# Aggregation phase: fewer PSUM accumulators, with the node-index row and per-edge scales held in PSUM

A Trainium2 kernel in raw Bass, reviewed for correctness before it was run.

## The reference

~~~python
import numpy as np
import jax
import jax.numpy as jnp
def _softmax(x, axis=-1):
    return jax.nn.softmax(x, axis=axis)
def _gelu(x):
    return jax.nn.gelu(x, approximate=True)
def _silu(x):
    return jax.nn.silu(x)
def _sigmoid(x):
    return jax.nn.sigmoid(x)
def _layernorm(x, axis=-1, eps=1e-05):
    m = jnp.mean(x, axis=axis, keepdims=True)
    v = jnp.var(x, axis=axis, keepdims=True)
    return (x - m) / jnp.sqrt(v + eps)
def _scatter_add(tgt, idx, src, axis=0):
    return tgt.at[idx].add(src)
def _segment_sum(src, seg, n):
    return jax.ops.segment_sum(src, seg, n)
kernel_name = 'mk_gnn_resnorm_d4_gnn_r8_16e9f8'
def setup_inputs(seed: int=0):
    np.random.seed(seed)
    _w = jnp.asarray
    def _rec_inputs():
        import jax
        import jax.numpy as jnp
        _gk = jax.random.key(seed)
        x = -0.0003713 + 1 * jax.random.normal(jax.random.fold_in(_gk, 1), (6250, 256), jnp.float32)
        src = jax.random.randint(jax.random.fold_in(_gk, 2), (100000,), 0, 6250, jnp.int32)
        dst = jnp.minimum((6250 * jax.random.uniform(jax.random.fold_in(_gk, 3), (100000,)) ** 2.0).astype(jnp.int32), 49999)
        _o = jnp.argsort(dst, stable=True)
        src = src[_o]
        dst = dst[_o]
        edge_attr3_1x1 = jax.random.uniform(jax.random.fold_in(_gk, 13), (100000, 1, 1), jnp.float32, 0.0, 0.999998)
        edge_weight = jax.random.uniform(jax.random.fold_in(_gk, 15), (100000,), jnp.float32, 0.0, 1)
        return (x, src, dst, edge_attr3_1x1, edge_weight)
    x, src, dst, edge_attr3_1x1, edge_weight = _rec_inputs()
    def _L0_gnn_setup():
        import jax, jax.numpy as jnp
        import numpy as np
        N, E = (6250, 100000)
        NFEAT, NHID, NCLASS, HEADS = (256, 256, 64, 4)
        NEG_SLOPE = 0.2
        def gat_conv(x, src, dst, W, a_src, a_dst, b):
            H, C = a_src.shape
            h = (x @ W).reshape(-1, H, C)
            alpha_s = jnp.einsum('nhc,hc->nh', h, a_src)
            alpha_d = jnp.einsum('nhc,hc->nh', h, a_dst)
            e = jax.nn.leaky_relu(alpha_s[src] + alpha_d[dst], NEG_SLOPE)
            m = jax.ops.segment_max(e, dst, num_segments=N)
            ex = jnp.exp(e - m[dst])
            s = jax.ops.segment_sum(ex, dst, num_segments=N)
            alpha = ex / (s[dst] + 1e-16)
            out = jax.ops.segment_sum(h[src] * alpha[:, :, None], dst, num_segments=N)
            return out.reshape(-1, H * C) + b
        key = jax.random.key(seed)
        ks = jax.random.split(key, 12)
        glorot = lambda k, shape: jax.random.normal(k, shape, jnp.float32) * jnp.sqrt(2.0 / (shape[0] + shape[-1]))
        x = jax.random.normal(ks[0], (N, NFEAT), jnp.float32)
        edge_index = jax.random.randint(ks[1], (2, E), 0, N, jnp.int64)
        W1 = glorot(ks[2], (NFEAT, HEADS * NCLASS))
        att_src1 = glorot(ks[3], (HEADS, NCLASS))
        att_dst1 = glorot(ks[4], (HEADS, NCLASS))
        b1 = jnp.zeros((HEADS * NCLASS,), jnp.float32)
        W2 = glorot(ks[5], (NHID, HEADS * NCLASS))
        att_src2 = glorot(ks[6], (HEADS, NCLASS))
        att_dst2 = glorot(ks[7], (HEADS, NCLASS))
        b2 = jnp.zeros((HEADS * NCLASS,), jnp.float32)
        return {'x': x, 'edge_index': edge_index, 'W1': W1, 'att_src1': att_src1, 'att_dst1': att_dst1, 'b1': b1, 'W2': W2, 'att_src2': att_src2, 'att_dst2': att_dst2, 'b2': b2}
    _L0_gnn_all = _L0_gnn_setup()
    _L0_gnn_in = {k: v for k, v in _L0_gnn_all.items() if k in ('W1', 'att_src1', 'att_dst1', 'b1', 'W2', 'att_src2', 'att_dst2', 'b2')}
    del _L0_gnn_all
    def _L1_gnn_setup():
        import jax, jax.numpy as jnp
        import numpy as np
        N = 6250
        E = 100000
        D = 256
        H = 256
        def _graph_conv(x, src, dst, W_rel, b, W_root):
            agg = jax.ops.segment_sum(x[src], dst, num_segments=N)
            return agg @ W_rel + b + x @ W_root
        key = jax.random.key(seed)
        ks = jax.random.split(key, 11)
        def lin(k, fan_in, shape):
            s = 1.0 / np.sqrt(fan_in)
            return jax.random.uniform(k, shape, jnp.float32, -s, s)
        return {'x': jax.random.normal(ks[0], (N, D), jnp.float32), 'edge_index': jax.random.randint(ks[1], (2, E), 0, N, dtype=jnp.int64), 'W1_rel': lin(ks[2], D, (D, H)), 'b1': lin(ks[3], D, (H,)), 'W1_root': lin(ks[4], D, (D, H)), 'W2_rel': lin(ks[5], H, (H, H)), 'b2': lin(ks[6], H, (H,)), 'W2_root': lin(ks[7], H, (H, H)), 'W3_rel': lin(ks[8], H, (H, H)), 'b3': lin(ks[9], H, (H,)), 'W3_root': lin(ks[10], H, (H, H))}
    _L1_gnn_all = _L1_gnn_setup()
    _L1_gnn_in = {k: v for k, v in _L1_gnn_all.items() if k in ('W1_rel', 'b1', 'W1_root', 'W2_rel', 'b2', 'W2_root', 'W3_rel', 'b3', 'W3_root')}
    del _L1_gnn_all
    def _L2_gnn_setup():
        import jax, jax.numpy as jnp
        import numpy as np
        BN_EPS = 1e-05
        def _batchnorm(h, gamma, beta):
            mean = jnp.mean(h, axis=0, keepdims=True)
            var = jnp.var(h, axis=0, keepdims=True)
            return (h - mean) * jax.lax.rsqrt(var + BN_EPS) * gamma + beta
        key = jax.random.key(seed)
        ks = jax.random.split(key, 10)
        N, E, D = (12500, 400000, 256)
        x = jax.random.normal(ks[0], (N, D), dtype=jnp.float32)
        edge_src = jax.random.randint(ks[1], (E,), 0, N, dtype=jnp.int32)
        edge_dst = jax.random.randint(ks[2], (E,), 0, N, dtype=jnp.int32)
        edge_vals = jnp.ones((E,), dtype=jnp.float32)
        n_norm = jax.random.uniform(ks[3], (N, 1), dtype=jnp.float32)
        s = 1.0 / np.sqrt(D)
        w1 = jax.random.uniform(ks[4], (D, D), jnp.float32, -s, s)
        gamma1 = jnp.ones((D,), jnp.float32)
        beta1 = jnp.zeros((D,), jnp.float32)
        w2 = jax.random.uniform(ks[5], (D, D), jnp.float32, -s, s)
        eps_weight = jnp.zeros((1,), jnp.float32)
        gamma_h = jnp.ones((D,), jnp.float32)
        beta_h = jnp.zeros((D,), jnp.float32)
        return {'x': x, 'edge_src': edge_src, 'edge_dst': edge_dst, 'edge_vals': edge_vals, 'n_norm': n_norm, 'w1': w1, 'gamma1': gamma1, 'beta1': beta1, 'w2': w2, 'eps_weight': eps_weight, 'gamma_h': gamma_h, 'beta_h': beta_h}
    _L2_gnn_all = _L2_gnn_setup()
    _L2_gnn_in = {k: v for k, v in _L2_gnn_all.items() if k in ('w1', 'gamma1', 'beta1', 'w2', 'eps_weight', 'gamma_h', 'beta_h')}
    del _L2_gnn_all
    def _L3_gnn_setup():
        import jax, jax.numpy as jnp
        import numpy as np
        N, F_IN, H, OUT, E = (4000, 256, 4, 64, 64000)
        NEG_SLOPE = 0.2
        key = jax.random.key(seed)
        ks = jax.random.split(key, 7)
        return {'feat': jax.random.normal(ks[0], (N, F_IN), dtype=jnp.float32), 'dist': jax.random.uniform(ks[1], (E, 1, 1), dtype=jnp.float32), 'W': jax.random.normal(ks[2], (F_IN, H * OUT), dtype=jnp.float32) * (1.0 / np.sqrt(F_IN)), 'w_att_src': jax.random.normal(ks[3], (1, H, OUT), dtype=jnp.float32) * 0.1, 'w_att_dst': jax.random.normal(ks[4], (1, H, OUT), dtype=jnp.float32) * 0.1, 'src': jax.random.randint(ks[5], (E,), 0, N, dtype=jnp.int32), 'dst': jax.random.randint(ks[6], (E,), 0, N, dtype=jnp.int32)}
    _L3_gnn_all = _L3_gnn_setup()
    _L3_gnn_in = {k: v for k, v in _L3_gnn_all.items() if k in ('W', 'w_att_src', 'w_att_dst')}
    del _L3_gnn_all
    return {'x': x, 'src': src, 'dst': dst, 'edge_attr3_1x1': edge_attr3_1x1, 'edge_weight': edge_weight, 'L0_gnn_W1': _L0_gnn_in['W1'], 'L0_gnn_att_src1': _L0_gnn_in['att_src1'], 'L0_gnn_att_dst1': _L0_gnn_in['att_dst1'], 'L0_gnn_b1': _L0_gnn_in['b1'], 'L0_gnn_W2': _L0_gnn_in['W2'], 'L0_gnn_att_src2': _L0_gnn_in['att_src2'], 'L0_gnn_att_dst2': _L0_gnn_in['att_dst2'], 'L0_gnn_b2': _L0_gnn_in['b2'], 'L1_gnn_W1_rel': _L1_gnn_in['W1_rel'], 'L1_gnn_b1': _L1_gnn_in['b1'], 'L1_gnn_W1_root': _L1_gnn_in['W1_root'], 'L1_gnn_W2_rel': _L1_gnn_in['W2_rel'], 'L1_gnn_b2': _L1_gnn_in['b2'], 'L1_gnn_W2_root': _L1_gnn_in['W2_root'], 'L1_gnn_W3_rel': _L1_gnn_in['W3_rel'], 'L1_gnn_b3': _L1_gnn_in['b3'], 'L1_gnn_W3_root': _L1_gnn_in['W3_root'], 'L2_gnn_w1': _L2_gnn_in['w1'], 'L2_gnn_gamma1': _L2_gnn_in['gamma1'], 'L2_gnn_beta1': _L2_gnn_in['beta1'], 'L2_gnn_w2': _L2_gnn_in['w2'], 'L2_gnn_eps_weight': _L2_gnn_in['eps_weight'], 'L2_gnn_gamma_h': _L2_gnn_in['gamma_h'], 'L2_gnn_beta_h': _L2_gnn_in['beta_h'], 'L3_gnn_W': _L3_gnn_in['W'], 'L3_gnn_w_att_src': _L3_gnn_in['w_att_src'], 'L3_gnn_w_att_dst': _L3_gnn_in['w_att_dst']}
def reference(x, src, dst, edge_attr3_1x1, edge_weight, L0_gnn_W1, L0_gnn_att_src1, L0_gnn_att_dst1, L0_gnn_b1, L0_gnn_W2, L0_gnn_att_src2, L0_gnn_att_dst2, L0_gnn_b2, L1_gnn_W1_rel, L1_gnn_b1, L1_gnn_W1_root, L1_gnn_W2_rel, L1_gnn_b2, L1_gnn_W2_root, L1_gnn_W3_rel, L1_gnn_b3, L1_gnn_W3_root, L2_gnn_w1, L2_gnn_gamma1, L2_gnn_beta1, L2_gnn_w2, L2_gnn_eps_weight, L2_gnn_gamma_h, L2_gnn_beta_h, L3_gnn_W, L3_gnn_w_att_src, L3_gnn_w_att_dst):
    import jax
    import jax.numpy as jnp
    def _L0_gnn_ref(x, edge_index, W1, att_src1, att_dst1, b1, W2, att_src2, att_dst2, b2):
        import jax, jax.numpy as jnp
        import numpy as np
        N, E = (6250, 100000)
        NFEAT, NHID, NCLASS, HEADS = (256, 256, 64, 4)
        NEG_SLOPE = 0.2
        def gat_conv(x, src, dst, W, a_src, a_dst, b):
            H, C = a_src.shape
            h = (x @ W).reshape(-1, H, C)
            alpha_s = jnp.einsum('nhc,hc->nh', h, a_src)
            alpha_d = jnp.einsum('nhc,hc->nh', h, a_dst)
            e = jax.nn.leaky_relu(alpha_s[src] + alpha_d[dst], NEG_SLOPE)
            m = jax.ops.segment_max(e, dst, num_segments=N)
            ex = jnp.exp(e - m[dst])
            s = jax.ops.segment_sum(ex, dst, num_segments=N)
            alpha = ex / (s[dst] + 1e-16)
            out = jax.ops.segment_sum(h[src] * alpha[:, :, None], dst, num_segments=N)
            return out.reshape(-1, H * C) + b
        loops = jnp.arange(N, dtype=edge_index.dtype)
        src = jnp.concatenate([edge_index[0], loops])
        dst = jnp.concatenate([edge_index[1], loops])
        x0 = jax.nn.relu(gat_conv(x, src, dst, W1, att_src1, att_dst1, b1))
        x2 = gat_conv(x0, src, dst, W2, att_src2, att_dst2, b2)
        return x2
    def _L1_gnn_ref(x, edge_index, W1_rel, b1, W1_root, W2_rel, b2, W2_root, W3_rel, b3, W3_root):
        import jax, jax.numpy as jnp
        import numpy as np
        N = 6250
        E = 100000
        D = 256
        H = 256
        def _graph_conv(x, src, dst, W_rel, b, W_root):
            agg = jax.ops.segment_sum(x[src], dst, num_segments=N)
            return agg @ W_rel + b + x @ W_root
        src, dst = (edge_index[0], edge_index[1])
        h = jax.nn.elu(_graph_conv(x, src, dst, W1_rel, b1, W1_root))
        h = jax.nn.elu(_graph_conv(h, src, dst, W2_rel, b2, W2_root))
        h = jax.nn.elu(_graph_conv(h, src, dst, W3_rel, b3, W3_root))
        return h
    def _L2_gnn_ref(x, edge_src, edge_dst, edge_vals, n_norm, w1, gamma1, beta1, w2, eps_weight, gamma_h, beta_h):
        import jax, jax.numpy as jnp
        import numpy as np
        BN_EPS = 1e-05
        def _batchnorm(h, gamma, beta):
            mean = jnp.mean(h, axis=0, keepdims=True)
            var = jnp.var(h, axis=0, keepdims=True)
            return (h - mean) * jax.lax.rsqrt(var + BN_EPS) * gamma + beta
        N = x.shape[0]
        msgs = edge_vals[:, None] * x[edge_src]
        agg = jax.ops.segment_sum(msgs, edge_dst, num_segments=N)
        y = agg + eps_weight * x
        h = jax.nn.relu(_batchnorm(y @ w1.T, gamma1, beta1))
        y = h @ w2.T
        y = y * n_norm
        y = _batchnorm(y, gamma_h, beta_h)
        y = jax.nn.relu(y)
        y = y + x
        return y
    def _L3_gnn_ref(feat, dist, W, w_att_src, w_att_dst, src, dst):
        import jax, jax.numpy as jnp
        import numpy as np
        N, F_IN, H, OUT, E = (4000, 256, 4, 64, 64000)
        NEG_SLOPE = 0.2
        n = feat.shape[0]
        ft = (feat @ W).reshape(n, H, OUT)
        e_src = jnp.sum(ft * w_att_src, axis=-1, keepdims=True)
        e_dst = jnp.sum(ft * w_att_dst, axis=-1, keepdims=True)
        e = e_src[src] + e_dst[dst]
        e = jnp.where(e >= 0, e, NEG_SLOPE * e)
        emax = jax.ops.segment_max(e, dst, num_segments=n)
        ex = jnp.exp(e - emax[dst])
        denom = jax.ops.segment_sum(ex, dst, num_segments=n)
        a = ex / denom[dst] * dist
        m = ft[src] * a
        out = jax.ops.segment_sum(m, dst, num_segments=n)
        return out.reshape(n, H * OUT)
    edge_index = jnp.stack([src, dst])
    deg = jnp.maximum(jax.ops.segment_sum(jnp.ones(dst.shape, jnp.float32), dst, num_segments=6250), 1.0)
    deg_isqrt = deg ** (-0.5)
    x = _layernorm(x + _L0_gnn_ref(x, edge_index, L0_gnn_W1, L0_gnn_att_src1, L0_gnn_att_dst1, L0_gnn_b1, L0_gnn_W2, L0_gnn_att_src2, L0_gnn_att_dst2, L0_gnn_b2), axis=-1)
    x = _layernorm(x + _L1_gnn_ref(x, edge_index, L1_gnn_W1_rel, L1_gnn_b1, L1_gnn_W1_root, L1_gnn_W2_rel, L1_gnn_b2, L1_gnn_W2_root, L1_gnn_W3_rel, L1_gnn_b3, L1_gnn_W3_root), axis=-1)
    x = _layernorm(x + _L2_gnn_ref(x, src, dst, edge_weight, deg_isqrt[:, None], L2_gnn_w1, L2_gnn_gamma1, L2_gnn_beta1, L2_gnn_w2, L2_gnn_eps_weight, L2_gnn_gamma_h, L2_gnn_beta_h), axis=-1)
    x = _layernorm(x + _L3_gnn_ref(x, edge_attr3_1x1, L3_gnn_W, L3_gnn_w_att_src, L3_gnn_w_att_dst, src, dst), axis=-1)
    return x
_drawn_inputs = setup_inputs
def setup_inputs(seed=0):
    import zlib
    import numpy as np
    out = dict(_drawn_inputs(seed))
    spreads = {'L0_gnn_b1': (0.0, 0.1),
     'L0_gnn_b2': (0.0, 0.1),
     'L2_gnn_gamma1': (1.0, 0.2),
     'L2_gnn_beta1': (0.0, 0.1),
     'L2_gnn_gamma_h': (1.0, 0.2),
     'L2_gnn_beta_h': (0.0, 0.1)}
    factors = {'L0_gnn_att_dst1': 9.987,
     'L0_gnn_att_dst2': 8.84,
     'L1_gnn_b2': 4.344,
     'L1_gnn_b3': 24.823,
     'L3_gnn_w_att_dst': 25.446,
     'L3_gnn_w_att_src': 3.848}
    for name, (base, spread) in spreads.items():
        noise = np.random.default_rng([zlib.crc32(name.encode()), seed]).standard_normal(out[name].shape)
        drawn = base * np.exp(spread * noise) if base else spread * noise
        out[name] = jnp.asarray(drawn.astype(out[name].dtype))
    for name, factor in factors.items():
        out[name] = (out[name] * factor).astype(out[name].dtype)
    return out
~~~

## The kernel before

This version passed the check below.

Parts that the change does not touch are left out, as marked.

~~~python
from contextlib import ExitStack
import concourse.bass as bass
from concourse import mybir
P = 128
N = 6250
E = 100000
D = 256
H = 4
C = D // H
NT = -(-N // P)
NTP = NT + NT % 2
NP = NTP * P
SP_, SC = 125, 800
U = 8
SLOTS = 4
BY_GATHER = 2
FAR = 2.0 ** 100
NCH = -(-(E // P + 1 + NT) // (U * SLOTS)) * U * SLOTS
EP = NCH * P
RUN = NCH // 32
RL = RUN * P
LOW, HIGH = 128, NT
RW = 4
MSG_ONE = D
MSG_P = D + 1
MSG_M = D + 1 + H
MSGW = D + 1 + 2 * H
NEG = -1.0e30
NO_NODE = -1.0
SLOPE = 0.2
EPS = 1e-5
ALU = mybir.AluOpType
ACT = mybir.ActivationFunctionType
AX = mybir.AxisListType
F32 = mybir.dt.float32
BF16 = mybir.dt.bfloat16
U16 = mybir.dt.uint16
I32 = mybir.dt.int32
assert E == SP_ * SC and NCH % (U * SLOTS) == 0 and NCH * P >= E + NT * (P - 1)
class Steps:
    def __init__(self, eng, sem):
        self.eng, self.sem, self.n = eng, sem, 0
    def __call__(self, ins):
        ins.then_inc(self.sem, 1)
        self.n += 1
        self.eng.wait_ge(self.sem, self.n)
def repeat_inner(ap, n):
    return ap.unsqueeze(2).to_broadcast([ap.shape[0], ap.shape[1], n])
def by_chunk(heads):
    return heads[:].rearrange("p h c -> p c h")
def pipeline(eng, *parts, slots=2):
    lags = [lag for _, lag in parts]
    peel = -(-(max(lags) + slots) // slots) * slots
    def step(n, r):
        for body, lag in parts:
            if not isinstance(n, int):
                body(n - lag if lag else n, (r - lag) % slots, False)
            elif 0 <= n - lag < NTP:
                body(n - lag, (n - lag) % slots, n - lag < slots)
    for n in range(peel):
        step(n, n % slots)
# ... lines 62 to 66 left out
def before(t, n):
    return isinstance(t, int) and t < n
def repeat_outer(ap, n):
    return ap.unsqueeze(1).to_broadcast([ap.shape[0], n, ap.shape[1]])
class Mem:
    def __init__(self, nc, ctx, phase):
        self.nc, self.ctx, self.phase, self.sems = nc, ctx, phase, []
    def sb(self, name, shape, dt=F32):
        return self.ctx.enter_context(self.nc.sbuf_tensor(f"{self.phase}_{name}", shape, dt))
    def ps(self, name, shape, dt=F32):
        return self.ctx.enter_context(self.nc.psum_tensor(f"{self.phase}_{name}", shape, dt))
    def sem(self, name):
        if not self.sems:
            self.ctx.callback(self.clear)
        self.sems.append(self.nc.alloc_semaphore(f"{self.phase}_{name}"))
# ... lines 82 to 85 left out
def setup_phase(nc, k, src, dst, ew, dist, x, table_x):
    with ExitStack() as ctx:
# ... lines 88 to 93 left out
        fall = m.sb("fall", [P, 1])
        fall_ps = m.ps("fall_ps", [P, 512])
        const_all, fall_made, fall_summed = m.sem("const_all"), m.sem("fall_made"), m.sem("fall_summed")
        edges_in = m.sem("edges_in")
# ... lines 98 to 119 left out
        def _(pool):
            st = Steps(pool, const)
            pool.iota(k.chunk_no[:], [[P * P, NQ]], base=0, channel_multiplier=P,
                      allow_small_or_imprecise_dtypes=True)
            pool.iota(k.iota[:], [[1, P]], base=0, channel_multiplier=0,
                      allow_small_or_imprecise_dtypes=True)
            st(pool.memset(k.ident[:], 0.0))
            st(pool.affine_select(out=k.ident[:], in_=k.ident[:], compare_op=ALU.not_equal, fill=1.0,
                                  base=0, pattern=[[-1, P]], channel_multiplier=1))
            pool.iota(k.partition[:], [[0, 1]], base=0, channel_multiplier=1,
                      allow_small_or_imprecise_dtypes=True)
            st(pool.memset(k.before[:], 1.0))
# ... lines 132 to 153 left out
NQ = NCH // P + 1
def tiles_of_chunks(dve, st, k, ends, chunk_at):
    st(dve.tensor_tensor(chunk_at[:], repeat_inner(k.chunk_no[:], NT), repeat_outer(ends[:, 0:NT], NQ), ALU.is_ge))
    st(dve.tensor_reduce(k.tile_of[:], chunk_at[:], AX.X, ALU.add))
    st(dve.tensor_scalar(k.tile_of[:], k.tile_of[:], float(NT - 1), None, op0=ALU.min))
# ... lines 159 to 161 left out
def place_sorted_phase(nc, k, rec_in, rec_to):
    with ExitStack() as ctx:
# ... lines 164 to 182 left out
        valid = m.sb("valid", [P, NQ, P])
        total_ps = m.ps("total_ps", [P, 512])
        dv, counted, masked = m.sem("dve"), m.sem("counted"), m.sem("masked")
        zero_made, rec_stored, totals_made, totals_summed = (
# ... lines 187 to 190 left out
        S = slice(0, SP_)
# ... lines 192 to 217 left out
        def _(dve):
# ... lines 219 to 224 left out
            def find(t, s):
                dve.tensor_scalar(mask[S, s], key[S], k.iota[S, bass.ds(t, 1)], None, op0=ALU.is_equal).then_inc(masked, 1)
            def count(t, s):
                dve.wait_ge(masked, t + 1)
# ... lines 229 to 254 left out
            st(dve.tensor_tensor(shift[:], shift[:], size[:], ALU.add))
            st(dve.tensor_tensor(chunk_at[:], repeat_inner(k.tile_of[:], NT), repeat_outer(k.iota[:, 0:NT], NQ), ALU.is_equal))
            for of_tile, of_chunk in ((shift, off), (real_end, left)):
                st(dve.tensor_tensor(picked[:], chunk_at[:], repeat_outer(of_tile[:], NQ), ALU.mult))
                st(dve.tensor_reduce(of_chunk[:], picked[:], AX.X, ALU.add))
            st(dve.tensor_tensor(off[:], off[:], k.chunk_no[:], ALU.add))
# ... lines 261 to 264 left out
            for rows, qs in ((slice(0, P), slice(0, nf)), (slice(0, rest), slice(nf, NQ))):
                n = qs.stop - qs.start
                here = rec[rows, qs]
                st(dve.tensor_tensor(valid[rows, qs], repeat_outer(k.iota[rows, :], n), repeat_inner(left[rows, qs], P), ALU.is_lt))
                st(dve.tensor_scalar(here[:, :, :, 1], here[:, :, :, 1], -NO_NODE, None, op0=ALU.add))
                for w in range(RW):
# ... lines 271 to 289 left out
def sort_phase(nc, k, name, buckets, high, rec_to):
    CB = 8
    with ExitStack() as ctx:
# ... lines 293 to 306 left out
        rec_ring = m.sb("rec_ring", [P, 2, CB, RW])
        chunk_at = m.sb("chunk_at", [P, NQ, NT]) if high else None
        pads = m.sb("pad_records", [P, NCH, RW]) if high else None
        pads_made, pads_stored = m.sem("pads_made"), m.sem("pads_stored")
        before_ps = m.ps("before_ps", [P, 512])
        total_ps = m.ps("total_ps", [P, 512])
        dv = m.sem(f"dve")
        in_loop = m.sem(f"bucket_steps")
# ... lines 315 to 322 left out
        S = slice(0, SP_)
# ... lines 324 to 330 left out
        def _(dve):
# ... lines 332 to 336 left out
            if high:
                st(dve.tensor_scalar(pos[S], key_i[S], 7, None, op0=ALU.arith_shift_right))
            else:
                st(dve.tensor_scalar(pos[S], key_i[S], LOW - 1, None, op0=ALU.bitwise_and))
            st(dve.tensor_copy(key[S], pos[S]))
# ... lines 342 to 344 left out
            with dve.Fori(0, buckets) as b:
                dve.tensor_scalar(mask[S], key[S], k.iota[S, bass.ds(b, 1)], None,
                                  op0=ALU.is_equal).then_inc(in_loop, 1)
                dve.wait_ge(in_loop, b * 4 + 1)
# ... lines 349 to 368 left out
            with dve.Fori(0, buckets) as b:
                dve.tensor_scalar(count[S], key[S], k.iota[S, bass.ds(b, 1)], base[S, bass.ds(b, 1)],
                                  op0=ALU.is_equal, op1=ALU.mult).then_inc(in_loop2, 1)
                dve.wait_ge(in_loop2, b * 2 + 1)
# ... lines 373 to 383 left out
        def _(act):
            def fill(s, at):
                act.copy(pos_ring[S, s, :], pos[S, bass.ds(at, CB)])
                act.copy(rec_ring[S, s].rearrange("p a b -> p (a b)"),
                         k.rec[S].rearrange("p a b -> p (a b)")[:, bass.ds(at * RW, CB * RW)]).then_inc(ring_full, 1)
            act.wait_ge(pos_made, 1)
            for s in range(2):
# ... lines 391 to 418 left out
def edges_phase(nc, k, rec_hi, rec_rows, flags_dram):
    with ExitStack() as ctx:
# ... lines 421 to 429 left out
        row = m.sb("row", [1, 3, P])
        tp = [m.ps(f"tp{n}", [P, P]) for n in range(2)]
        rows_ps = m.ps("rows_ps", [P, 512])
        rec_ps = [m.ps(f"rec_ps{n}", [P, RW, P]) for n in range(2)]
        loaded, dv, stored = m.sem("loaded"), m.sem("dve"), m.sem("stored")
        rec_turned, rec_made = m.sem("rec_turned"), m.sem("rec_made")
# ... lines 436 to 452 left out
        def _(dve):
# ... lines 454 to 457 left out
            dve.wait_ge(rec_made, len(columns))
            dve.tensor_copy(dst4[:], repeat_outer(rec[:, 1, :], H)).then_inc(dst4_made, 1)
            st(dve.tensor_copy(k.src[:], rec[:, 0, :]))
            st(dve.tensor_scalar(low_i[:], k.src[:], 7, None, op0=ALU.arith_shift_right))
# ... lines 462 to 522 left out
def codes_phase(nc, k, rec, codes_dram):
    nf, rest = NCH // P, NCH % P
    with ExitStack() as ctx:
        m = Mem(nc, ctx, "codes")
        ints = m.sb("ints", [P, 2, nf + 1, P], I32)
        low = m.sb("low", [P, 2, nf + 1, P], I32)
        none = m.sb("none", [P, nf + 1, P])
        codes = m.sb("codes", [P, 3, nf + 1, P], BF16)
        dv, made, stored = m.sem("dve"), m.sem("made"), m.sem("stored")
        block = ctx.enter_context(nc.Block())
        @block.sync
        def _(sp):
            sp.wait_ge(made, 1)
            for n in range(3):
                row = codes_dram[n].rearrange("(c e) -> c e", e=P)
                sp.dma_start(row[0:nf * P].rearrange("(q p) e -> p q e", p=P), codes[:, n, 0:nf]).then_inc(stored, 16)
                sp.dma_start(row[nf * P:NCH], codes[0:rest, n, nf]).then_inc(stored, 16)
            sp.wait_ge(stored, 96)
        @block.vector
        def _(dve):
            st = Steps(dve, dv)
            for rows, qs in ((slice(0, P), slice(0, nf)), (slice(0, rest), slice(nf, nf + 1))):
                at = (rows, qs)
                st(dve.tensor_scalar(none[at], rec[rows, qs, :, 1], 0.0, float(8 * P), op0=ALU.is_lt, op1=ALU.mult))
                for n in range(2):
                    st(dve.tensor_scalar(rec[rows, qs, :, n], rec[rows, qs, :, n], 0.0, None, op0=ALU.max))
                    st(dve.tensor_copy(ints[rows, n, qs], rec[rows, qs, :, n]))
                    st(dve.tensor_scalar(low[rows, n, qs], ints[rows, n, qs], P - 1, None, op0=ALU.bitwise_and))
                st(dve.tensor_tensor(codes[rows, 0, qs], low[rows, 1, qs], none[at], ALU.add))
                st(dve.tensor_copy(codes[rows, 1, qs], low[rows, 0, qs]))
                st(dve.tensor_scalar(ints[rows, 0, qs], ints[rows, 0, qs], 7, None, op0=ALU.arith_shift_right))
                st(dve.tensor_copy(codes[rows, 2, qs], ints[rows, 0, qs]))
            dve.sem_inc(made, 1)
class Ring:
    def __init__(self, m):
        self.messages = m.sb("messages", [P, SLOTS, U, MSGW])
        self.index = m.sb("index", [P, SLOTS, U], I32)
        self.gathered = [m.sem(f"gathered{s}") for s in range(SLOTS)]
    def gather(self, pool, table, s):
        for j in range(U):
            pool.indirect_dma_start(
                out=self.messages[:, s, j, 0:D], out_offset=None, in_=table,
                in_offset=bass.IndirectOffsetOnAxis(ap=self.index[:, s, j:j + 1], axis=0),
            ).then_inc(self.gathered[s], 16)
def aggregate_phase(nc, k, name, table, acc, scale, head_scale, softmax, width, started=None):
    with ExitStack() as ctx:
        m = Mem(nc, ctx, name)
        slots = started or Ring(m)
        ring, index, gathered = slots.messages, slots.index, slots.gathered
        member = m.sb("member", [P, 2, U, P])
        sums = [m.ps(f"sums{j}", [P, 512]) for j in range(U)]
        turn = m.sem("gather_turn")
        index_ready = m.sem("index_ready")
        set_up = m.sem("set_up")
        prepared = m.sem("prepared")
        member_made = m.sem("member_made")
        chunk_summed = m.sem("chunk_summed")
        chunk_added = m.sem("chunk_added")
        half_cleared = m.sem("half_cleared")
        block = ctx.enter_context(nc.Block())
        half = NTP * MSGW // 2
        assert head_scale == (started is not None)
        units = NCH // U
        @block.gpsimd
        def _(pool):
            if started:
                pool.memset(acc[:, half:], 0.0).then_inc(half_cleared, 1)
            with pool.Fori(1 if started else 0, units // SLOTS) as i:
                for s in range(SLOTS):
                    pool.wait_ge(index_ready, i * SLOTS + s + 1)
                    pool.sem_inc(turn, 1)
                    slots.gather(pool, table, s)
        @block.scalar
        def _(act):
            def fill(s, u, index_too):
                if softmax:
                    ins = act.copy(ring[:, s, :, MSG_P:MSG_P + H],
                                   by_chunk(k.numer)[:, bass.ds(u * U, U), :])
                if width > MSG_M:
                    ins = act.copy(ring[:, s, :, MSG_M:MSG_M + H],
                                   by_chunk(k.first_max)[:, bass.ds(u * U, U), :])
                if index_too:
                    ins = act.copy(index[:, s, :], k.src[:, bass.ds(u * U, U)])
                ins.then_inc(index_ready, 1)
            act.wait_ge(set_up, 1)
            for s in range(SLOTS):
                fill(s, s, not started)
            with act.Fori(1, units // SLOTS) as i:
                for s in range(SLOTS):
                    act.wait_ge(chunk_summed, i * (SLOTS * U) + (s + 1 - SLOTS) * U)
                    fill(s, i * SLOTS + s, True)
        @block.vector
        def _(dve):
            def begin(i, s):
                u = i * SLOTS + s
                dve.wait_ge(index_ready, u + 1)
                dve.tensor_tensor(member[:, s % 2], repeat_outer(k.iota[:], U),
                                  repeat_inner(k.local[:, bass.ds(u * U, U)], P), ALU.is_equal).then_inc(member_made, 1)
            def take(i, s):
                dve.wait_ge(gathered[s], i * (16 * U) + 16 * U)
                msgs = ring[:, s, :, 0:D]
                if scale is None:
                    dve.sem_inc(prepared, 1)
                elif head_scale:
                    heads = msgs.rearrange("p j (h f) -> p j h f", h=H)
                    weights = by_chunk(scale)[:, bass.ds((i * SLOTS + s) * U, U), :]
                    dve.tensor_tensor(heads, heads, weights.unsqueeze(3).to_broadcast([P, U, H, C]),
                                      ALU.mult).then_inc(prepared, 1)
                else:
                    u = i * SLOTS + s
                    dve.tensor_tensor(msgs, msgs, repeat_inner(scale[:, bass.ds(u * U, U)], D),
                                      ALU.mult).then_inc(prepared, 1)
            def add(i, s):
                u = i * SLOTS + s
                offs = nc.values_load_multi_w_load_instructions(
                    k.tile_off[0:1, bass.ds(u * U, U)], engines=(mybir.EngineType.DVE,),
                    min_val=0, max_val=(NT - 1) * MSGW, skip_runtime_bounds_check_because="made so")[1]
                for j in range(U):
                    dve.wait_ge(chunk_summed, u * U + (j + 1))
                    dve.wait_ge(chunk_added, u * U + (j + 1))
                    at = acc[:, bass.ds(offs[j], width)]
                    dve.tensor_tensor(at, at, sums[j][:, 0:width], ALU.add).then_inc(chunk_added, 1)
            dve.memset(ring[:, :, :, MSG_ONE], 1.0).then_inc(set_up, 1)
            begin(0, 0)
            if started:
                take(0, 0)
                dve.memset(acc[:, 0:half], 0.0).then_inc(chunk_added, 1)
                dve.wait_ge(half_cleared, 1)
            else:
                dve.memset(acc, 0.0).then_inc(chunk_added, 1)
                take(0, 0)
            with dve.Fori(0, units // SLOTS - 1) as i:
                for s in range(SLOTS):
                    following = (i + (s + 1) // SLOTS, (s + 1) % SLOTS)
                    begin(*following)
                    take(*following)
                    add(i, s)
            last = units // SLOTS - 1
            for s in range(SLOTS):
                following = (last, s + 1) if s + 1 < SLOTS else None
                if following:
                    begin(*following)
                    take(*following)
                add(last, s)
        @block.tensor
        def _(pe):
            def sum_unit(i, s, first):
                u = i * SLOTS + s
                pe.wait_ge(member_made, u + 1)
                pe.wait_ge(prepared, u + 1)
                for j in range(U):
                    if not first:
                        pe.wait_ge(chunk_added, u * U + (j + 2 - U))
                    pe.matmul(sums[j][:, 0:width], member[:, s % 2, j, :], ring[:, s, j, 0:width],
                              start=True, stop=True).then_inc(chunk_summed, 1)
            for s in range(SLOTS):
                sum_unit(0, s, s == 0)
            with pe.Fori(1, units // SLOTS) as i:
                for s in range(SLOTS):
                    sum_unit(i, s, False)
def project_phase(nc, k, name, table_in, w, att_src, att_dst, table_h):
    WE = D + 2 * H
    with ExitStack() as ctx:
        m = Mem(nc, ctx, name)
        w_sb = m.sb("w", [P, 2, WE])
        att = m.sb("att", [P, 2, D])
        prod = m.sb("prod", [P, 2, D])
        xin = m.sb("xin", [P, 4, D])
        xt = m.sb("xt", [P, 2, D])
        h_out = m.sb("h_out", [P, 4, D])
        xt_ps = [m.ps(f"xt_ps{s}", [P, 512]) for s in range(2)]
        h_ps = [m.ps(f"h_ps{s}", [P, 512]) for s in range(2)]
        w_in, dv = m.sem("w_in"), m.sem("dve")
        w_ready = m.sem("w_ready")
        loaded = [m.sem(f"loaded{s}") for s in range(4)]
        stored = [m.sem(f"stored{s}") for s in range(4)]
        turned, xt_made, summed, h_made = m.sem("turned"), m.sem("xt_made"), m.sem("summed"), m.sem("h_made")
        block = ctx.enter_context(nc.Block())
        @block.sync
        def _(sp):
            for c in range(2):
                sp.dma_start(w_sb[:, c, 0:D], w[c * P:(c + 1) * P, :]).then_inc(w_in, 16)
            for n, a in enumerate((att_src, att_dst)):
                flat = a.rearrange("h c -> (h c)") if len(a.shape) == 2 else a.rearrange("a h c -> (a h c)")
                sp.dma_start(att[:, n, :], flat.partition_broadcast(P)).then_inc(w_in, 16)
            def load(t, s, first):
                if not first:
                    sp.wait_ge(turned, t - 3)
                sp.dma_start(xin[:, s, :], table_in[bass.ds(t * P, P), :]).then_inc(loaded[s], 16)
            pipeline(sp, (load, 0), slots=4)
        @block.tensor
        def _(pe):
            pe.wait_ge(w_ready, 1)
            def turn(t, s, first):
                pe.wait_ge(loaded[s], (t - s) * 4 + 16)
                if not before(t, 2):
                    pe.wait_ge(xt_made, t - 1)
                for c in range(2):
                    ins = pe.transpose(xt_ps[s % 2][:, c * P:(c + 1) * P], xin[:, s, c * P:(c + 1) * P], k.ident[:])
# ... lines 722 to 764 left out
def lookup_phase(nc, k, name, codes_dram, att_dram, z, z_self):
    NS = H * NT
    LP = U - BY_GATHER
    with ExitStack() as ctx:
# ... lines 769 to 780 left out
        dst_sum = m.sb("dst_sum", [P, 2, U, 2 * H])
        src_ps = [m.ps(f"src_ps{s}", [P, LP, 256]) for s in range(2)]
        dst_ps = [m.ps(f"dst_ps{s}", [P, 512]) for s in range(2)]
        dv, parts_made = m.sem("dve"), m.sem("parts_made")
        codes_in = [m.sem(f"codes_in{s}") for s in range(SLOTS)]
        gathered = [m.sem(f"gathered{s}") for s in range(SLOTS)]
        turn = m.sem("gather_turn")
        index_ready, att_stored = m.sem("index_ready"), m.sem("att_stored")
# ... lines 789 to 793 left out
        def _(sp):
            sp.dma_start(att_dram.rearrange("(p t) a -> p (t a)", p=P), k.att[:]).then_inc(att_stored, 16)
            def load(u, s, first):
                if not first:
                    sp.wait_ge(member_made, u + 1 - SLOTS)
                at = u * (U * P)
                sp.dma_start(dst_codes[:, s], codes_dram[0, bass.ds(at, U * P)].partition_broadcast(P)).then_inc(codes_in[s], 16)
                sp.dma_start(src_codes[:, s], codes_dram[1:3, bass.ds(at, LP * P)].partition_broadcast(P)).then_inc(codes_in[s], 16)
            for s in range(SLOTS):
                load(s, s, True)
# ... lines 804 to 817 left out
        def _(pool):
            pool.wait_ge(att_stored, 16)
            with pool.Fori(0, units // SLOTS) as i:
                for s in range(SLOTS):
                    pool.wait_ge(index_ready, i * SLOTS + s + 1)
                    pool.sem_inc(turn, 1)
                    for j in range(BY_GATHER):
                        pool.indirect_dma_start(
                            out=rows[:, s, j, :], out_offset=None, in_=att_dram,
                            in_offset=bass.IndirectOffsetOnAxis(ap=index[:, s, j:j + 1], axis=0),
                        ).then_inc(gathered[s], 16)
        @block.vector
        def _(dve):
            st = Steps(dve, dv)
            for h in range(H):
                ins = dve.tensor_scalar(other[:, h, :], k.iota[:, 0:NT], k.partition[:], None, op0=ALU.is_equal)
            st(ins)
            st(dve.tensor_scalar(other[:], other[:], -1.0, FAR, op0=ALU.add, op1=ALU.mult))
# ... lines 836 to 848 left out
            def pick(i, r):
# ... lines 850 to 856 left out
                dve.wait_ge(dst_summed, u + 1)
                if z_self is not None:
                    zs = by_chunk(z_self)[:, bass.ds(u * U, U), :]
                    dve.tensor_tensor(zs, dst[:, :, 0:H], dst[:, :, H:], ALU.add)
                dve.wait_ge(gathered[r], i * (16 * BY_GATHER) + 16 * BY_GATHER)
                dve.tensor_tensor(by_chunk(z)[:, bass.ds(u * U + LP, BY_GATHER), :], rows[:, r, :, 0:H],
                                  dst[:, LP:, H:], ALU.add)
                dve.wait_ge(reduced, u + 1)
                dve.tensor_tensor(by_chunk(z)[:, bass.ds(u * U, LP), :], picked[:, s], dst[:, 0:LP, H:],
                                  ALU.add).then_inc(taken, 1)
            prepare(0, 0)
# ... lines 868 to 877 left out
        def _(pe):
# ... lines 879 to 901 left out
            with pe.Fori(1, units // 2) as i:
                for s in range(2):
                    look(i, s, False)
def softmax_phase(nc, k, name, flags_dram, z, z_self, scaled, ring, table):
    with ExitStack() as ctx:
        m = Mem(nc, ctx, name)
        breaks = m.sb("breaks", [P, RL + 1])
        z_scan = m.sb("z_scan", [P, RL])
        self_scan = m.sb("self_scan", [P, RL]) if z_self is not None else None
        fwd = m.sb("fwd", [P, RL])
        back = m.sb("back", [P, RL])
        row = m.sb("row", [1, 2, P + 2])
        carry = m.sb("carry", [P, 2])
        tp = [m.ps(f"tp{n}", [P, P]) for n in range(4)]
        row_ps = m.ps("row_ps", [P, 512])
        flags_in, dv = m.sem("flags_in"), m.sem("dve")
        leaky_made, turned, taken_v, taken_a = m.sem("leaky_made"), m.sem("turned"), m.sem("taken_dve"), m.sem("taken_act")
# ... lines 919 to 921 left out
        block = ctx.enter_context(nc.Block())
        both = z_self is not None
        by_run = lambda t: t[:].rearrange("p h (r c) -> p c (h r)", c=RUN)
        @block.sync
# ... lines 926 to 928 left out
        def _(pe):
            pe.wait_ge(leaky_made, 1)
            for c in range(RUN):
# ... lines 932 to 934 left out
                if both:
                    if c >= 2:
                        pe.wait_ge(taken_v, c - 1)
                    pe.transpose(tp[2 + c % 2][:], by_run(z_self)[:, c], k.ident[:]).then_inc(turned, 1)
            for n, (source, at) in enumerate(((fwd, RL - 1), (back, 0))):
                pe.wait_ge(last_made, n + 1)
                pe.transpose(row_ps[0:1, 0:P], source[:, at:at + 1], k.ident[:]).then_inc(row_made, 1)
                pe.wait_ge(row_carried, n + 1)
                pe.transpose(row_ps[:, 256 + n:257 + n], row[0:1, 1, 0:P], k.ident[0:1, 0:1]).then_inc(carry_made, 1)
# ... lines 944 to 947 left out
            for c in range(RUN):
# ... lines 949 to 951 left out
                if both:
                    if c >= 2:
                        pe.wait_ge(taken_v, RUN + c - 1)
                    pe.transpose(tp[2 + c % 2][:], fwd[:, c * P:(c + 1) * P], k.ident[:]).then_inc(turned, 1)
        per = 2 if both else 1
        @block.gpsimd
        def _(pool):
            for s in range(SLOTS):
                pool.wait_ge(index_ready, s + 1)
                ring.gather(pool, table, s)
        @block.scalar
        def _(act):
            for s in range(SLOTS):
                act.copy(ring.index[:, s, :], k.src[:, s * U:(s + 1) * U]).then_inc(index_ready, 1)
            for c in range(RUN):
                act.wait_ge(turned, per * c + 1)
# ... lines 968 to 974 left out
        def _(dve):
            st = Steps(dve, dv)
            for t in (z, z_self) if both else (z,):
                st(dve.scalar_tensor_tensor(t[:], t[:], SLOPE, t[:], op0=ALU.mult, op1=ALU.max))
            dve.sem_inc(leaky_made, 1)
# ... lines 980 to 1024 left out
            dve.tensor_tensor(k.numer[:], z[:], k.numer[:], ALU.subtract).then_inc(numer_made, 1)
            if scaled is not None:
                dve.wait_ge(numer_made, 2)
                dve.tensor_tensor(scaled[:], k.numer[:], repeat_outer(k.dist[:], H), ALU.mult)
SEG = 10
assert NTP % SEG == 0
def attention_end_phase(nc, k, name, acc, table_h, own, bias, residual, table_out):
    with ExitStack() as ctx:
# ... lines 1033 to 1050 left out
        def by_tile(ap):
            return ap.unsqueeze(1).to_broadcast([P, SEG, D])
        @block.sync
        def _(sp):
            if own:
                sp.dma_start(bias_sb[:], bias.partition_broadcast(P)).then_inc(small_in, 16)
            for n, s, ts in segs:
                if n >= 2:
                    sp.wait_ge(seg_made, n - 1)
                if own:
                    sp.dma_start(h_in[:, s], rows(table_h, ts)).then_inc(h_loaded[s], 16)
                if residual is not None:
                    sp.dma_start(x_in[:, s], rows(residual, ts)).then_inc(x_loaded[s], 16)
        @block.scalar
        def _(act):
            if own:
                act.wait_ge(numer_ready, 1)
                act.activation(zn[:], zn[:], ACT.Exp).then_inc(numer_made, 1)
            if residual is None:
                for n, s, ts in segs:
                    act.wait_ge(seg_made, n + 1)
# ... lines 1072 to 1076 left out
        def _(pool):
            if own:
                pool.wait_ge(small_in, 16)
                pool.wait_ge(weights_made, 1)
                for n, s, ts in segs:
                    pool.wait_ge(h_loaded[s], 16 * (n // 2 + 1))
                    for t in range(SEG):
                        rows_h = h_in[:, s, t].rearrange("p (h f) -> p h f", h=H)
                        ins = pool.tensor_tensor(rows_h, rows_h, repeat_inner(zn[:, ts.start + t, :], C), ALU.mult)
                    ins.then_inc(h_scaled, 1)
                    if residual is not None:
                        pool.wait_ge(x_loaded[s], 16 * (n // 2 + 1))
                        pool.tensor_tensor(x_in[:, s], x_in[:, s], by_tile(bias_sb[:]), ALU.add).then_inc(x_biased, 1)
        @block.vector
        def _(dve):
            st = Steps(dve, dv)
            sums_p = acc3[:, :, MSG_P:MSG_P + H]
            if own:
# ... lines 1095 to 1097 left out
                st(dve.tensor_scalar(no_edge[:], acc3[:, :, MSG_ONE], 0.5, None, op0=ALU.is_lt))
                st(dve.tensor_tensor(mx[:], zn[:], repeat_inner(no_edge[:], H), ALU.mult))
                st(dve.tensor_tensor(mx[:], mx[:], acc3[:, :, MSG_M:MSG_M + H], ALU.add))
                st(dve.tensor_tensor(zn[:], zn[:], mx[:], ALU.subtract))
# ... lines 1102 to 1104 left out
                st(dve.tensor_scalar(inv[:], inv[:], 1e-16, None, op0=ALU.add))
            else:
                st(dve.tensor_scalar(inv[:], sums_p, 1e-30, None, op0=ALU.max))
            st(dve.reciprocal(inv[:], inv[:]))
# ... lines 1109 to 1112 left out
            for n, s, ts in segs:
                here = acc3[:, ts, 0:D]
                for t in range(SEG):
                    row = acc3[:, ts.start + t, 0:D].rearrange("p (h f) -> p h f", h=H)
                    ins = dve.tensor_tensor(row, row, repeat_inner(inv[:, ts.start + t, :], C), ALU.mult)
                st(ins)
                if own:
                    dve.wait_ge(h_scaled, n + 1)
                    st(dve.tensor_tensor(here, here, h_in[:, s], ALU.add))
                if residual is None:
                    dve.tensor_tensor(here, here, by_tile(bias_sb[:]), ALU.add).then_inc(seg_made, 1)
                else:
                    dve.wait_ge(*((x_biased, n + 1) if own else (x_loaded[s], 16 * (n // 2 + 1))))
                    dve.tensor_tensor(here, here, x_in[:, s], ALU.add).then_inc(seg_made, 1)
def layernorm_phase(nc, k, name, acc, table_out, out, made_stats=None):
    with ExitStack() as ctx:
        m = Mem(nc, ctx, name)
        stats = made_stats or m.sb("stats", [P, NTP, 6])
        mean = m.sb("mean", [P, NTP])
        var = m.sb("var", [P, NTP])
# ... lines 1133 to 1167 left out
        def _(sp):
            n_stored = 0
            for n, ts in segs:
                sp.wait_ge(normed, n + 1)
                if out is None:
                    parts = [(table_out, ts.stop)]
                else:
                    parts = [(out, min(N // P, ts.stop))]
                for table, stop in parts:
                    sp.dma_start(table[ts.start * P:stop * P, :].rearrange("(t p) d -> p t d", p=P),
                                 acc3[:, ts.start:stop, 0:D]).then_inc(stored, 16)
                    n_stored += 16
                if out is not None and stop < ts.stop:
                    sp.dma_start(out[stop * P:N, :], acc3[0:N % P, stop, 0:D]).then_inc(stored, 16)
                    n_stored += 16
            sp.wait_ge(stored, n_stored)
def graph_conv_phase(nc, k, name, acc, table_in, w_rel, w_root, bias, table_out, residual, row_stats):
    with ExitStack() as ctx:
# ... lines 1186 to 1194 left out
        low = m.sb("low", [P, 2, D])
        t_ps = [m.ps(f"t_ps{s}", [P, 512]) for s in range(2)]
        y_ps = [m.ps(f"y_ps{s}", [P, 512]) for s in range(2)]
        w_in = m.sem("w_in")
        loaded = [m.sem(f"loaded{s}") for s in range(4)]
# ... lines 1200 to 1254 left out
        def _(dve):
# ... lines 1256 to 1264 left out
            def finish(t, s, first):
# ... lines 1266 to 1268 left out
                dve.wait_ge(lowered, t + 1)
                if residual is None:
                    if not first:
                        dve.wait_ge(stored[s], (t - s) * 4)
                    dve.scalar_tensor_tensor(y_out[:, s, :], y[:, b, :], 0.0, low[:, b, :],
                                             op0=ALU.max, op1=ALU.add).then_inc(y_made, 1)
                else:
                    dve.scalar_tensor_tensor(y[:, b, :], y[:, b, :], 0.0, low[:, b, :],
                                             op0=ALU.max, op1=ALU.add).then_inc(elu_made, 1)
# ... lines 1278 to 1280 left out
            def stat(t, s, first):
                dve.wait_ge(y_made, t + 1)
                dve.bn_stats(row_stats[:].rearrange("p t s -> p (t s)")[:, bass.ds(t * 6, 6)], acc[:, bass.ds(t * MSGW, D)])
            pipeline(dve, (start, 0), (finish, 1), *([] if residual is None else [(stat, 2)]), slots=4)
        @block.gpsimd
        def _(pool):
            if residual is None:
                def store(t, s, first):
                    pool.wait_ge(y_made, t + 1)
# ... lines 1290 to 1299 left out
def batch_norm_layer_phase(nc, k, name, acc, table_in, w1, gamma1, beta1, w2, eps_weight, gamma_h, beta_h, norm_dram, row_stats):
    NB = 512
    blocks = [(b, min(NB, NP - b)) for b in range(0, NP, NB)]
    with ExitStack() as ctx:
# ... lines 1304 to 1361 left out
        def _(pe):
# ... lines 1363 to 1369 left out
            pe.wait_ge(deg_root, 1)
            pe.transpose(ps[2][:, 0:P], deg[:], k.ident[:]).then_inc(deg_turned, 1)
            pe.wait_ge(wT_made, 1)
            pe.wait_ge(degT_made, 1)
# ... lines 1374 to 1410 left out
        def _(act):
            act.wait_ge(deg_made, 1)
            act.activation(deg[:, 0:NTP], deg[:, 0:NTP], ACT.Sqrt).then_inc(deg_made, 1)
            def tile(t, s, first):
                act.wait_ge(turned, t + 1)
                if not first:
                    act.wait_ge(summed, t - 1)
                act.copy(yT[:, s, :], ps[s][:, 0:D]).then_inc(yT_made, 1)
            pipeline(act, (tile, 0))
            def root_of_var(n):
# ... lines 1421 to 1441 left out
        def _(dve):
# ... lines 1443 to 1449 left out
            dve.wait_ge(deg_turned, 1)
            dve.tensor_copy(degT[:], ps[2][:, 0:P]).then_inc(degT_made, 1)
            dve.wait_ge(w_turned, 1)
            for n in range(2):
# ... lines 1454 to 1462 left out
            def take(t, s, first):
                dve.wait_ge(summed, t + 1)
                dve.tensor_copy(zT[:, :, bass.ds(t * P, P)], ps[2 + s % 2][:, 0:D].rearrange("p (c n) -> p c n", c=2)).then_inc(z_made, 1)
            def stat_tile(t, s, first):
                w = max(0, min(P, N - t * P)) if isinstance(t, int) else P
# ... lines 1468 to 1506 left out
def build_program(nc, a, out):
    k = Shared()
    def dram(name, shape, dt=F32):
        return nc.dram_tensor(name, shape, dt).ap()
# ... lines 1511 to 1602 left out
def kernel(**inputs):
# ... lines 1604 to 1608 left out
    for name, value in inputs.items():
        arrays[name] = np.ascontiguousarray(value)
        args[name] = nc.dram_tensor(name, arrays[name].shape, mybir.dt.from_np(arrays[name].dtype),
                                    kind="ExternalInput").ap()
    out = nc.dram_tensor("out", (N, D), F32, kind="ExternalOutput").ap()
# ... lines 1614 to 1616 left out
~~~

## The change

The aggregation phase cuts its chunk accumulators from eight PSUM banks to four and uses one freed bank for VectorE operands. The index row `k.iota` is copied there once, and each unit's edge scales are copied there just before they multiply the gathered messages. The membership compare and the scale multiply then each take one input from PSUM and one from SBUF. VectorE therefore needs the SBUF read interface it shares with GpSimd less often while GpSimd generates descriptors for the gathers.

~~~diff
--- before.py
+++ after.py
@@ -12,8 +12,9 @@
 NP = NTP * P
 SP_, SC = 125, 800
 U = 8
 SLOTS = 4
+SUMS = 4
 BY_GATHER = 2
 FAR = 2.0 ** 100
 NCH = -(-(E // P + 1 + NT) // (U * SLOTS)) * U * SLOTS
 EP = NCH * P
@@ -569,9 +570,14 @@
         m = Mem(nc, ctx, name)
         slots = started or Ring(m)
         ring, index, gathered = slots.messages, slots.index, slots.gathered
         member = m.sb("member", [P, 2, U, P])
-        sums = [m.ps(f"sums{j}", [P, 512]) for j in range(U)]
+        sums = [m.ps(f"sums{j}", [P, 512]) for j in range(SUMS)]
+        wide = H if head_scale else 1
+        operands = m.ps("operands", [P, 512])
+        iota_ps = operands[:, 0:P]
+        scale_ps = operands[:, P:P + U * wide]
+        iota_made, scale_here = m.sem("iota_made"), m.sem("scale_here")
         turn = m.sem("gather_turn")
         index_ready = m.sem("index_ready")
         set_up = m.sem("set_up")
         prepared = m.sem("prepared")
@@ -615,24 +621,29 @@
         def _(dve):
             def begin(i, s):
                 u = i * SLOTS + s
                 dve.wait_ge(index_ready, u + 1)
-                dve.tensor_tensor(member[:, s % 2], repeat_outer(k.iota[:], U),
+                dve.tensor_tensor(member[:, s % 2], repeat_outer(iota_ps, U),
                                   repeat_inner(k.local[:, bass.ds(u * U, U)], P), ALU.is_equal).then_inc(member_made, 1)
             def take(i, s):
-                dve.wait_ge(gathered[s], i * (16 * U) + 16 * U)
+                u = i * SLOTS + s
                 msgs = ring[:, s, :, 0:D]
-                if scale is None:
+                if head_scale:
+                    dve.tensor_copy(scale_ps.rearrange("p (c h) -> p c h", h=H),
+                                    by_chunk(scale)[:, bass.ds(u * U, U), :]).then_inc(scale_here, 1)
+                    dve.wait_ge(gathered[s], i * (16 * U) + 16 * U)
+                    dve.wait_ge(scale_here, u + 1)
+                    heads = msgs.rearrange("p j (h f) -> p j h f", h=H)
+                    weights = scale_ps.rearrange("p (c h) -> p c h", h=H).unsqueeze(3).to_broadcast([P, U, H, C])
+                    dve.tensor_tensor(heads, heads, weights, ALU.mult).then_inc(prepared, 1)
+                elif scale is not None:
+                    dve.tensor_copy(scale_ps, scale[:, bass.ds(u * U, U)]).then_inc(scale_here, 1)
+                    dve.wait_ge(gathered[s], i * (16 * U) + 16 * U)
+                    dve.wait_ge(scale_here, u + 1)
+                    dve.tensor_tensor(msgs, msgs, repeat_inner(scale_ps, D), ALU.mult).then_inc(prepared, 1)
+                else:
+                    dve.wait_ge(gathered[s], i * (16 * U) + 16 * U)
                     dve.sem_inc(prepared, 1)
-                elif head_scale:
-                    heads = msgs.rearrange("p j (h f) -> p j h f", h=H)
-                    weights = by_chunk(scale)[:, bass.ds((i * SLOTS + s) * U, U), :]
-                    dve.tensor_tensor(heads, heads, weights.unsqueeze(3).to_broadcast([P, U, H, C]),
-                                      ALU.mult).then_inc(prepared, 1)
-                else:
-                    u = i * SLOTS + s
-                    dve.tensor_tensor(msgs, msgs, repeat_inner(scale[:, bass.ds(u * U, U)], D),
-                                      ALU.mult).then_inc(prepared, 1)
             def add(i, s):
                 u = i * SLOTS + s
                 offs = nc.values_load_multi_w_load_instructions(
                     k.tile_off[0:1, bass.ds(u * U, U)], engines=(mybir.EngineType.DVE,),
@@ -640,10 +651,12 @@
                 for j in range(U):
                     dve.wait_ge(chunk_summed, u * U + (j + 1))
                     dve.wait_ge(chunk_added, u * U + (j + 1))
                     at = acc[:, bass.ds(offs[j], width)]
-                    dve.tensor_tensor(at, at, sums[j][:, 0:width], ALU.add).then_inc(chunk_added, 1)
+                    dve.tensor_tensor(at, at, sums[j % SUMS][:, 0:width], ALU.add).then_inc(chunk_added, 1)
             dve.memset(ring[:, :, :, MSG_ONE], 1.0).then_inc(set_up, 1)
+            dve.tensor_copy(iota_ps, k.iota[:]).then_inc(iota_made, 1)
+            dve.wait_ge(iota_made, 1)
             begin(0, 0)
             if started:
                 take(0, 0)
                 dve.memset(acc[:, 0:half], 0.0).then_inc(chunk_added, 1)
@@ -670,11 +683,11 @@
                 u = i * SLOTS + s
                 pe.wait_ge(member_made, u + 1)
                 pe.wait_ge(prepared, u + 1)
                 for j in range(U):
-                    if not first:
-                        pe.wait_ge(chunk_added, u * U + (j + 2 - U))
-                    pe.matmul(sums[j][:, 0:width], member[:, s % 2, j, :], ring[:, s, j, 0:width],
+                    if not first or j >= SUMS:
+                        pe.wait_ge(chunk_added, u * U + (j + 2 - SUMS))
+                    pe.matmul(sums[j % SUMS][:, 0:width], member[:, s % 2, j, :], ring[:, s, j, 0:width],
                               start=True, stop=True).then_inc(chunk_summed, 1)
             for s in range(SLOTS):
                 sum_unit(0, s, s == 0)
             with pe.Fori(1, units // SLOTS) as i:
~~~

## The check

The check is the build for the chip, then a run in the instruction-level simulator with its race detector on. The run must end, and the outputs must be finite and agree with the reference within bounds. The ways it can end:

A. it passes
B. a data race: two accesses to the same memory (SBUF, PSUM or DRAM) that nothing orders, a PSUM bank conflict among them
C. a semaphore race: a wait that different increments can meet, or an increment or clear that is not ordered with a wait and can change what the wait sees
D. deadlock or hang: instructions wait on each other for ever, whether the build finds the cycle, the simulator stops, or the run times out
E. NaN or inf turns up in an output or on the way
F. wrong values: finite, but they differ from the reference by more than the check allows
G. a read of memory that was never written or still holds another tile's data, or an access out of bounds
H. the build refuses the kernel: no space, an operand or instruction that the hardware rules do not allow, or a check of the builder such as low-precision accumulation
I. the chip stops the program with an error

## The review, before the run

**Accumulator reuse.** Number chunks g = 8u + j.
- The matmul for g writes `sums[j % SUMS]`. Since 8 is a multiple of 4, that bank was last read by the add of g − 4.
- `chunk_added` is 1 after the clear of `acc`, so that add has completed at (g − 4 + 1) + 1 = g − 2. The wait `u * U + (j + 2 - SUMS)` equals g − 2, which is exact.
- In unit 0, j = 0..3 write fresh banks. `if not first or j >= SUMS` makes j = 4 wait for 2, meaning the clear plus add 0.
- The add reads `sums[j % SUMS]` after `chunk_summed` reaches g + 1, so matmul and add name the same bank.

**Deadlock.** PE now stops in mid-unit at j = 4 until add(u, 0).
- VectorE reaches add(u) after `begin` and `take` of u + 1.
- Those need the gather of u + 1, whose refill waits only until units up to u − 3 are summed. VectorE has already seen unit u − 1 summed in add(u − 1).
- PE's j = 0..3 of unit u need only adds of unit u − 1. No cycle appears, including in the peeled last trip.

**`member` ring.** `begin(u+2)` overwrites the slot PE read in unit u. add(u) waits for all eight sums of unit u first. This is unchanged and still holds.

**Operand bank, read after write.** Only VectorE touches `operands`, so no other engine can collide with it there. The index row is followed by `dve.wait_ge(iota_made, 1)`. Each scale copy is followed by `dve.wait_ge(scale_here, u + 1)`. `take` runs once per unit in order and increments once, so value u + 1 belongs to that copy alone.

**Operand bank, write after read.** This place deserves the least trust. `scale_ps` has one buffer, and take(u+1) overwrites what take(u)'s multiply read.
- In steady state add(u − 1) lies between them. Its j = 7 wait needs add j = 6 complete, and that add was issued after the multiply.
- The existing kernel already relies on a later increment covering earlier instructions of the same engine. The loop writing `other[:, h, :]` before a single `st(ins)` is one example.
- Between take(0) and take(1) no wait covers the multiply. Only the clear of `acc` (when `started`) and `begin(0, 1)` intervene.
- What remains is a same-engine overwrite on an in-order queue. The Trainium skill's page "VectorE: DVE Perf Modes" says a following operation does not start until the pipe drains, though one that is not held starts earlier. It warns about same-engine read-after-write, which the new code guards.
- The printed bodies of `find` and `count` leave open whether the passing kernel uses the same pattern. `find` writes `mask[S, s]` with no preceding wait in its body, and `count` waits only on `masked`. The ring depth is not shown, so this is not conclusive.

**Hardware rules.**
- The Trainium skill's "PSUM — Partial Sum Buffer" page allows one PSUM tensor input per VectorE instruction. The compare takes PSUM plus `k.local`, the multiply takes PSUM plus the ring, and the add takes PSUM plus `acc`.
- The PSUM writes go to an fp32 tensor. The phase uses 4 + 1 = 5 banks where it used 8.

**Shapes.**
- `scale_ps` is 32 columns with heads and 8 without, ending at column 160 of 512.
- The copy pairs [P, 8, 4] with [P, 8, 4]. The broadcast to [P, 8, 4, 64] matches `heads`, and `repeat_inner(scale_ps, D)` gives [P, 8, 256].

**Branch order.** `head_scale` is now tested before `scale is None`. Head scaling goes with a started ring, which is the attention case where scales exist. Plain sums still take `sem_inc(prepared, 1)`.

**Uninitialised reads and numerics.** Only written columns of `operands` are read. The copies put the same numbers in fp32, and the order of additions into `acc` is unchanged.

**Semaphores.** The two new ones come from `m.sem`, so the phase's clear covers them. Each is incremented and waited on only by VectorE.

Chances: A 0.81, B 0.09, C 0.015, D 0.02, E 0.005, F 0.015, G 0.01, H 0.03, I 0.005.

Forecast: A

## The result

The version failed with a data race.

~~~text
RaceCondition: Single-core race (core 0)
WRITE(l0aa_operands) without proper synchronization with prior op READ(l0aa_operands) which is DVE instruction #1168, but this WRITE is only synchronized with DVE instructions through #1167.
Prior Instruction I-3334 : DVE TensorTensor wait:S[l0aa_scale_here]>=1 out=[dt.float32@l0ag_messages_set:[[8480, 128], [265, 8], [1, 256]]] in=[dt.float32@l0ag_messages_set:[[8480, 128], [265, 8], [1, 256]], dt.float32@l0aa_operands_set+128:[[512, 128], [1, 32], [0, 64]]] op=AluOpType.mult  update:S[l0aa_prepared]++1
Current Instruction I-3356 : DVE TensorCopy out=[dt.float32@l0aa_operands_set+128:[[512, 128], [1, 32]]] in=[dt.float32@k_numer_set:R[DVE_tmp_3357][[3328, 128], [1, 8], [832, 4]]]  update:S[l0aa_scale_here]++1
~~~

## The repair

A later version passed the same check. Against the failing version:

~~~diff
--- before.py
+++ after.py
@@ -621,18 +621,20 @@
         def _(dve):
             def begin(i, s):
                 u = i * SLOTS + s
                 dve.wait_ge(index_ready, u + 1)
                 dve.tensor_tensor(member[:, s % 2], repeat_outer(iota_ps, U),
                                   repeat_inner(k.local[:, bass.ds(u * U, U)], P), ALU.is_equal).then_inc(member_made, 1)
             def take(i, s):
                 u = i * SLOTS + s
                 msgs = ring[:, s, :, 0:D]
+                if scale is not None and not before(u, 1):
+                    dve.wait_ge(prepared, u)
                 if head_scale:
                     dve.tensor_copy(scale_ps.rearrange("p (c h) -> p c h", h=H),
                                     by_chunk(scale)[:, bass.ds(u * U, U), :]).then_inc(scale_here, 1)
                     dve.wait_ge(gathered[s], i * (16 * U) + 16 * U)
                     dve.wait_ge(scale_here, u + 1)
                     heads = msgs.rearrange("p j (h f) -> p j h f", h=H)
                     weights = scale_ps.rearrange("p (c h) -> p c h", h=H).unsqueeze(3).to_broadcast([P, U, H, C])
                     dve.tensor_tensor(heads, heads, weights, ALU.mult).then_inc(prepared, 1)
                 elif scale is not None:
~~~

## Why

**The fault.** `scale_ps` is a single buffer. Each `take` that has scales first fills it with a `dve.tensor_copy(scale_ps...` and then reads it in the multiply that increments `prepared`. The new code waits between copy and multiply (`dve.wait_ge(scale_here, u + 1)`). It adds no wait on the multiply before the next `take`'s copy. Between units 0 and 1 that leaves a write-after-read on one engine to queue order, and the race detector did not accept queue order as synchronisation.

**The message.**
- The prior read is the head-scale multiply: it waits for `l0aa_scale_here` at 1 and reads 32 columns of `l0aa_operands`, so it belongs to `take(0, 0)`, unit 0.
- The current write is a TensorCopy into the same 32 columns, with a register-held address on `k_numer`, so it sits inside the `Fori`.
- The first copy after unit 0's multiply in code order is `take(0, 1)`, unit 1, at i = 0 and s = 0.
- The multiply is #1168 and VectorE is known to be done only through #1167. Only waits stand between the scale copy and the multiply, so #1167 is most likely that copy, known complete through `scale_here >= 1`. The message does not print #1167.

**Why nothing covers it.** The ring belongs to `l0ag`, so this is the `started` branch. After unit 0's multiply VectorE issues these in code order:
1. The memset of `acc[:, 0:half]`, whose increment of `chunk_added` is not yet waited on.
2. `dve.wait_ge(half_cleared, 1)`, which GpSimd's memset meets without waiting on VectorE.
3. `begin(0, 1)`, which waits for `index_ready >= 2`. ScalarE's first fills wait only for `set_up`, which VectorE raised before the multiply.
4. The copy of `take(0, 1)`.

The first wait that implies the multiply is done is `dve.wait_ge(scale_here, u + 1)` in `take(0, 1)` itself, at value 2; next are those in `add(0, 0)` (`chunk_added >= 1`, and `chunk_summed >= 1`, since PE waits for `prepared >= 1`). All of these come after that copy.

**Later units.** Before `take(u + 1)` for u ≥ 1 stands `add(u - 1)`. Its last wait is `chunk_added >= 8u`. The count is 1 + 8(u − 1) + 7 = 8u once add j = 6 of that unit is done, and that add follows unit u's multiply in the queue. By this count the hole is only between units 0 and 1. The run stopped there, so this is not shown by a run of the failing version.

The path with one scale per edge has the same hole. It calls `take(0, 0)` after the clear of `acc`, so only `begin(0, 1)` intervenes. That path was not reached in the failing run.

**The repair.** Its two added lines are the whole change:
- `if scale is not None and not before(u, 1):` skips unit 0, which has no predecessor, and plain sums, which never write `scale_ps`.
- `dve.wait_ge(prepared, u)` holds the copy until the multiply of unit u − 1 is complete. `prepared` is raised once per `take`, so at this point at most u increments have been issued, and value u includes that multiply.

It cures the ordering on every trip and in both scaled branches; it does not hide it from the checker. It adds no deadlock, because the awaited multiply stands earlier in the same queue. By the count above it is redundant from unit 2 on. A wait on `prepared` only before the copy of unit 1 might suffice (not run).

## On a chip

Harm on a chip looks unlikely: VectorE's queue is strict FIFO, and on the reported path the acc memset and the membership compare run between the multiply and the overwriting copy. The Trainium skill's page "VectorE: DVE Perf Modes" measures stale same-engine read-after-write and says one intervening DVE op removes it. Nothing shown measures this write-after-read, so this is an inference and no chip run supports it.

## The review in hindsight

The review found the exact place and let it go. It wrote "Between take(0) and take(1) no wait covers the multiply" and then "What remains is a same-engine overwrite on an in-order queue."

It took the chip's pipeline drain as an answer to a question about the race detector, which here did not count the multiply as complete without a wait that implied it.

Its example of `other[:, h, :]` before `st(ins)` rightly supports the steady-state step, that a later increment covers earlier instructions. It gives no cover between take(0) and take(1), where no such wait stands. The comparison with `find` and `count` rested on a `count` body that is only partly printed and on a ring depth that, as the review itself said, is not shown, so it could not close the suspicion.

Printed code pointed the other way. In the placement phase `picked` is read by `st(dve.tensor_reduce(of_chunk[:], picked[:], AX.X, ALU.add))` and overwritten in the next round, and `st` waits for the read to complete first.

The review's accumulator counts hold up, and the later version that passed keeps them unchanged. Its steady-state argument about `add(u - 1)` correctly narrowed the hole to the prologue. With the hole located and no wait named, B deserved far more than 0.09.

## What to carry to other kernels

When a single scratch buffer is refilled every trip, list both edges: the wait from fill to use, and the wait from use to the next fill, even when one engine does everything. In a software pipeline, check the second edge separately in the prologue, because the step that covers it in steady state may not have run yet. For a same-engine overwrite like this one, this checker wants a wait whose value implies the earlier read has finished, or an explicit drain. An in-order queue alone did not satisfy it.
